# A change to a kernel

A Trainium2 kernel in raw Bass. Each change is traced through the code before it is run; then its result is given, and at the end why.

## The inputs

From the reference program:

~~~python
kernel_name = 'mk_seq_preln_d2_jaxref_r4_5b9f25'
~~~

The reference program's inputs, by name, type and shape:

~~~text
L0_attn_x: float32 [2, 2048, 256]
L0_attn_norm_w: float32 [256]
L0_attn_norm_b: float32 [256]
L0_attn_W_in: float32 [256, 1024]
L0_attn_conv_w: float32 [512, 1, 4]
L0_attn_conv_b: float32 [512]
L0_attn_W_x: float32 [512, 96]
L0_attn_W_dt: float32 [64, 512]
L0_attn_b_dt: float32 [512]
L0_attn_A_log: float32 [512, 16]
L0_attn_D: float32 [512]
L0_attn_W_out: float32 [512, 256]
L0_ffn_sim_matrix: float32 [256, 16]
L0_ffn_gates: float32 [16]
L0_ffn_q_proj: float32 [16, 256, 64]
L0_ffn_k_proj: float32 [16, 256, 64]
L0_ffn_v_proj: float32 [16, 256, 64]
L0_ffn_o_proj: float32 [16, 64, 256]
L1_attn_Wq: float32 [256, 256]
L1_attn_bq: float32 [256]
L1_attn_Wk: float32 [64, 256]
L1_attn_bk: float32 [64]
L1_attn_Wv: float32 [64, 256]
L1_attn_bv: float32 [64]
L1_attn_Wo: float32 [256, 256]
L1_attn_bo: float32 [256]
L1_ffn_q_proj_w: float32 [128, 256]
L1_ffn_router_w: float32 [48, 128]
L1_ffn_aux_keys: float32 [1024, 128]
L1_ffn_aux_values: float32 [1024, 256]
L1_ffn_reliability_mask: float32 [1024]
L1_ffn_unc_w1: float32 [64, 256]
L1_ffn_unc_b1: float32 [64]
L1_ffn_unc_w2: float32 [1, 64]
L1_ffn_unc_b2: float32 [1]
L1_ffn_gate_w1: float32 []
L1_ffn_gate_bias: float32 []
~~~

## The kernel

This version passes the check below. Parts that the changes do not touch are left out, as marked.

~~~python
import numpy as np
import concourse.bass as bass
from concourse import mybir
from contextlib import ExitStack
FP32 = mybir.dt.float32
BF16 = mybir.dt.bfloat16
ALU = mybir.AluOpType
ACT = mybir.ActivationFunctionType
AXIS_X = mybir.AxisListType.X
ds = bass.ds
B, L, D = 2, 2048, 256
T = B * L
TILE = 128
NT = T // TILE
CH = 512
TPC = CH // TILE
NCH = T // CH
CPB = L // CH
KD = D // 128
DI, DTR, NS, KC = 512, 64, 16, 4
NDI = DI // 128
EPS = 1e-5
class Chain:
    def __init__(self, eng, sem, base=0):
        self.eng, self.sem, self.base, self.n = eng, sem, base, 0
    def mark(self, ins):
        ins.then_inc(self.sem, 1)
        self.n += 1
    def wait(self):
        self.eng.wait_ge(self.sem, self.base + self.n)
    def step(self, ins):
        self.mark(ins)
        self.wait()
# ... lines 34 to 37 left out
    def sb(self, name, shape, dt=FP32):
        return self.enter_context(self.nc.sbuf_tensor(f"{self.name}_{name}", shape, dt))
    def ps(self, name, shape, dt=FP32):
        return self.enter_context(self.nc.psum_tensor(f"{self.name}_{name}", shape, dt))
    def sem(self, name):
        self.sems.append(self.nc.alloc_semaphore(f"{self.name}_{name}"))
        return self.sems[-1]
# ... lines 45 to 64 left out
CHUNK_LN_MARKS = TPC + 6 + TPC
def at_least(eng, sem, value):
    if not isinstance(value, int) or value > 0:
        eng.wait_ge(sem, value)
def mamba_front(nc, a):
    with Scope(nc, "front") as s:
        x, xh, xr = (s.sb(n, [128, TPC, D]) for n in ("x", "xh", "xr"))
# ... lines 72 to 93 left out
        half_ready, var_ready, rstd_ready = s.sem("half_ready"), s.sem("var_ready"), s.sem("rstd_ready")
        xh_ready, xr_ready, xn_ready, xnT_psum, xnT_ready = (s.sem(n) for n in (
            "xh_ready", "xr_ready", "xn_ready", "xnT_psum", "xnT_ready"))
# ... lines 97 to 110 left out
        with nc.Block() as block:
# ... lines 112 to 183 left out
            def _(dve):
                LN = CHUNK_LN_MARKS
# ... lines 186 to 331 left out
def selective_scan(nc, a):
# ... lines 333 to 337 left out
    BQ = NS // 4
# ... lines 339 to 346 left out
    with Scope(nc, "scan") as s:
# ... lines 348 to 366 left out
        BC = a["BC"]
# ... lines 368 to 465 left out
                def finish(u):
                    dve.wait_ge(sum_done, 2 * (u + 1) * G_UNIT)
                    dve.wait_ge(g_in[u % 2], (u // 2 + 1) * 16)
                    for m in range(MP):
                        nc.vector.tensor_tensor(g[:, u % 2, m, :], y_acc[:, m, :], g[:, u % 2, m, :], ALU.mult).then_inc(y_ready, 1)
# ... lines 471 to 498 left out
                def add(G, half):
                    u, n = divmod(G, G_UNIT)
                    pe.wait_ge(hc_ready, 4 * G + 2 * (half + 1))
                    if n == 0 and half == 0:
                        at_least(pe, y_ready, u * MP)
                    for i in range(2):
                        tile = 2 * half + i
                        for m in range(MP):
                            last = nc.tensor.matmul(y_acc[:, m, tile * 128:(tile + 1) * 128], hcT[:, G % NHC, tile, m * 128:(m + 1) * 128], ident[:],
                                                    start=(n == 0 and tile == 0), stop=(n == NS - 1 and tile == TPC - 1), is_transpose=True, skip_group_check=True)
                    last.then_inc(sum_done, 1)
# ... lines 510 to 534 left out
NE, HD = 16, 64
QKV = 3 * HD
def expert_front(nc, a):
    with Scope(nc, "moe") as s:
# ... lines 539 to 546 left out
        x1, xh, sq = s.sb("x1", [128, TPC, D]), s.sb("xh", [128, TPC, D]), s.sb("sq", [128, D])
        st, var, rstd = s.sb("st", [128, TPC, 8]), s.sb("var", [128, TPC]), s.sb("rstd", [128, TPC])
        ssq, ssq_clamped, inv_norm = s.sb("ssq", [128, TPC]), s.sb("ssq_clamped", [128, TPC]), s.sb("inv_norm", [128, TPC])
        xT = s.sb("xT", [128, KD, CH])
        logit, gated, active, shifted, expd, rw = (s.sb(n, [128, TPC, NE]) for n in ("logit", "gated", "active", "shifted", "expd", "rw"))
        top, top_idx, top_f = s.sb("top", [128, TPC, 8]), s.sb("top_idx", [128, TPC, 8], mybir.dt.uint32), s.sb("top_f", [128, TPC, 8])
# ... lines 553 to 560 left out
        pX = s.ps("pX", [128, CH])
        pQK = s.ps("pQK", [128, CH])
        w_loaded, y_in, x1_out, rw_out, qk_out, v_out = (s.sem(n) for n in ("w_loaded", "y_in", "x1_out", "rw_out", "qk_out", "v_out"))
        dve_sem, const_set, sim_ready, ssq_ready = (s.sem(n) for n in ("dve_sem", "const_set", "sim_ready", "ssq_ready"))
        x1_psum, x1_ready, var_ready, rstd_ready, xh_ready, norm_ready, inv_ready = (s.sem(n) for n in (
            "x1_psum", "x1_ready", "var_ready", "rstd_ready", "xh_ready", "norm_ready", "inv_ready"))
        xT_psum, xT_ready, lg_psum, lg_read, shift_ready, exp_ready, rw_ready = (s.sem(n) for n in (
            "xT_psum", "xT_ready", "lg_psum", "lg_read", "shift_ready", "exp_ready", "rw_ready"))
# ... lines 569 to 575 left out
        with nc.Block() as block:
# ... lines 577 to 630 left out
            GATE = 10 + 4 * TPC
            MIX = 2 * PAIRS * TPC
            @block.vector
            def _(dve):
                def head(c, base):
                    ch = Chain(dve, dve_sem, base)
                    dve.wait_ge(y_in, (c + 1) * 32)
                    dve.wait_ge(x1_out, c * 16)
                    for j in range(TPC):
                        dve.wait_ge(x1_psum, c * TPC + j + 1)
                        nc.vector.tensor_tensor(x1[:, j, :], pX[:, (j % 2) * D:(j % 2 + 1) * D], xr[:, j, :], ALU.add).then_inc(x1_ready, 1)
                    dve.wait_ge(x1_ready, (c + 1) * TPC)
                    dve.wait_ge(xT_psum, c)
                    dve.wait_ge(norm_ready, c * TPC)
                    chunk_layernorm(nc, ch, x1, xh, st, var, rstd, var_ready, rstd_ready, c + 1)
                    ch.wait()
                    dve.sem_inc(xh_ready, 1)
                    assert ch.n == HEAD, ch.n
# ... lines 649 to 687 left out
                def mix(c, j, base):
                    ch = Chain(dve, dve_sem, base + j * 2 * PAIRS)
                    for e in range(NE):
# ... lines 691 to 695 left out
                        if e < 2:
                            ins = nc.vector.tensor_scalar(dst, src, rw[:, j, e:e + 1], None, ALU.mult)
                        else:
                            dve.wait_ge(dve_sem, ch.base + e - 1)
                            ins = nc.vector.scalar_tensor_tensor(dst, src, rw[:, j, e:e + 1], dst, ALU.mult, ALU.add)
# ... lines 701 to 711 left out
                for k in range(KD):
                    ins = nc.vector.tensor_tensor(sim[:, k, :], sim[:, k, :], sim_inv[:], ALU.mult)
# ... lines 714 to 717 left out
                PER = GATE + MIX + HEAD
# ... lines 719 to 732 left out
            def _(act):
                def head(c):
                    act.wait_ge(xh_ready, c + 1)
                    act.wait_ge(ssq_ready, c)
                    for j in range(TPC):
                        if j:
                            act.wait_ge(norm_ready, c * TPC + j)
                        nc.scalar.activation(sq[:], xh[:, j, :], ACT.Square, accum_out=ssq[:, j:j + 1]).then_inc(norm_ready, 1)
# ... lines 741 to 765 left out
            def _(pe):
# ... lines 767 to 797 left out
                def bank_free(c, n):
                    PER = GATE + MIX + HEAD
# ... lines 800 to 837 left out
def causal_attention(nc, a):
# ... lines 839 to 841 left out
    KO = NE * HD // 128
    with Scope(nc, "causal") as s:
# ... lines 844 to 852 left out
        pS = s.ps("pS", [128, L])
# ... lines 854 to 874 left out
        with nc.Block() as block:
# ... lines 876 to 911 left out
            def _(dve):
                with dve.Fori(0, B) as b:
# ... lines 914 to 934 left out
                    def add(qt):
                        dve.wait_ge(o_psum, b * QT + qt + 1)
                        if qt == 0:
                            dve.wait_ge(x_in, (b + 1) * 16)
                        nc.vector.tensor_tensor(x[:, qt, :], pO[:, 0:D], x[:, qt, :], ALU.add).then_inc(x_ready, 1)
                    def move(qt, g):
                        n = FIRST[qt] + g
                        w = min(GRP, qt + 1 - g * GRP) * 128
                        dve.wait_ge(pT_psum, b * PER_B + n + 1)
                        nc.vector.tensor_copy(probsT[:, bank("p", n), 0:w], pT[:, bank("p", n), 0:w]).then_inc(pT_moved, 1)
# ... lines 945 to 976 left out
            def _(pe):
                with pe.Fori(0, B) as b:
                    def scores(qt):
                        pe.wait_ge(exp_done, b * QT + qt)
                        n = (qt + 1) * 128
                        for k0 in range(0, n, CH):
                            w = min(CH, n - k0)
                            last = nc.tensor.matmul(pS[:, k0:k0 + w], qT[:, qt * 128:(qt + 1) * 128], kT[:, k0:k0 + w], start=True, stop=True)
                        last.then_inc(s_psum, 1)
# ... lines 986 to 993 left out
                    def mixed_transposes(t):
                        pe.wait_ge(mix_ready, b * QT + t + 1)
                        src = mixed[:, t % 2, :, :].rearrange("p e d -> p (e d)")
# ... lines 997 to 1002 left out
                    def outputs(t, m0, m1):
                        for m in range(m0, m1):
# ... lines 1005 to 1008 left out
                            ins = nc.tensor.matmul(pO[:, 0:D], mixedT[:, m, :], w_o[:, m, :], start=(m == 0), stop=(m == KO - 1))
# ... lines 1010 to 1049 left out
NH, NKV, HW = 16, 4, 16
KVD = NKV * HW
def rotary_front(nc, a):
    with Scope(nc, "rot") as s:
# ... lines 1054 to 1061 left out
        x, xh = s.sb("x", [128, 2, TPC, D]), s.sb("xh", [128, TPC, D])
        st, var, rstd = s.sb("st", [128, TPC, 8]), s.sb("var", [128, TPC]), s.sb("rstd", [128, TPC])
        xT = s.sb("xT", [128, 2, KD, CH])
# ... lines 1065 to 1074 left out
             "dve_sem", "half_set", "var_ready", "rstd_ready", "xh_ready", "xT_psum", "xT_ready", "p_psum", "straight_ready",
             "crossed_ready", "q_ready", "part0", "part1", "rest_ready", "part2", "v_psum", "v_ready", "parts_out", "v_out"))
        x_view, v_view = (a[n].rearrange("(n p) d -> p n d", p=128) for n in ("x2", "v1"))
        W = D + KVD
# ... lines 1079 to 1086 left out
        with nc.Block() as block:
# ... lines 1088 to 1095 left out
                def body(c, pair, par, last):
                    if not (isinstance(c, int) and c + 2 >= NCH):
                        sp.wait_ge(xh_ready, c + 1)
                        sp.dma_start(x[:, par, :, :], x_view[:, ds((c + 2) * TPC, TPC), :]).then_inc(x_in[par], 16)
                    sp.wait_ge(v_ready, (c + 1) * TPC)
                    sp.dma_start(v_view[:, ds(c * TPC, TPC), :], v[:]).then_inc(v_out, 16)
                    for i, done in enumerate((part0, part1, part2)):
                        sp.wait_ge(done, (c + 1) * NPC)
                        q_dst = a["q_parts"][i, :, ds(c * CH, CH)].rearrange("(m p) t -> p m t", p=128)
                        sp.dma_start(q_dst, part[i][:, 0:NQ, :]).then_inc(parts_out, 16)
                        sp.dma_start(a["k_parts"][i, :, ds(c * CH, CH)], part[i][0:KVD, NQ, :]).then_inc(parts_out, 16)
# ... lines 1107 to 1110 left out
            def _(pool):
# ... lines 1112 to 1116 left out
                def add(c):
                    for m, r in enumerate(ROWS):
                        pool.wait_ge(crossed_ready, c * NPC + m + 1)
                        pool.wait_ge(rest_ready, c * NPC)
                        nc.gpsimd.tensor_tensor(q[0:r, m, :], straight[0:r, m, :], crossed[0:r, m, :], ALU.add).then_inc(q_ready, 1)
# ... lines 1122 to 1127 left out
            def _(dve):
                LN = CHUNK_LN_MARKS
# ... lines 1130 to 1169 left out
                def body(c, pair, par, last):
                    if not last:
                        move_in(c + 1, 1 - par)
                    act.wait_ge(parts_out, c * 16 * NOUT)
                    for m, r in enumerate(ROWS):
                        act.wait_ge(q_ready, c * NPC + m + 1)
                        nc.scalar.activation(part[0][0:r, m, :], q[0:r, m, :], ACT.Copy).then_inc(part0, 1)
                    for m, r in enumerate(ROWS):
                        act.wait_ge(rest_ready, c * NPC + m + 1)
                        nc.scalar.activation(part[1][0:r, m, :], rest[0:r, m, :], ACT.Copy).then_inc(part1, 1)
                every_chunk(act, body)
            @block.tensor
            def _(pe):
# ... lines 1183 to 1191 left out
                def body(c, pair, par, last):
                    pe.wait_ge(xT_ready, (c + 1) * KD)
                    for m, r in enumerate(ROWS):
                        for w, done in enumerate((straight_ready, crossed_ready)):
# ... lines 1196 to 1200 left out
                            for k in range(KD):
                                ins = nc.tensor.matmul(pP[0:r, n % 4, :], w_qk[:, k, w * W + m * 128:w * W + m * 128 + r], xT[:, par, k, :], start=(k == 0), stop=(k == KD - 1))
# ... lines 1203 to 1206 left out
                    for j in range(TPC):
                        for k in range(KD):
                            ins = nc.tensor.matmul(pV[:, j * KVD:(j + 1) * KVD], xT[:, par, k, j * 128:(j + 1) * 128], w_v[:, k, :], start=(k == 0), stop=(k == KD - 1))
# ... lines 1210 to 1212 left out
def full_attention(nc, a):
    G = NH // NKV
    QC = L // CH
# ... lines 1216 to 1250 left out
    with Scope(nc, "attn") as s:
# ... lines 1252 to 1263 left out
        ctx = s.sb("ctx", [128, 4, G, HW])
# ... lines 1265 to 1285 left out
        with nc.Block() as block:
            @block.sync
            def _(sp):
                def load_k(bg, par, tile, rows, k0, n, sem):
                    b, g = bg // NKV, bg % NKV
                    for row, part in rows:
                        src = a["k_parts"][part, ds(g * HW, HW), ds(b * L + k0, n)]
# ... lines 1293 to 1296 left out
                def load_q(bg, qc, rows):
                    b, g = bg // NKV, bg % NKV
                    for row, part in rows:
                        src = a["q_parts"][part, ds(g * G * HW, G * HW), ds(b * L + qc * CH, CH)].rearrange("(h r) t -> r h t", h=G)
# ... lines 1301 to 1337 left out
            def _(pool):
# ... lines 1339 to 1352 left out
                def split(u, h):
# ... lines 1354 to 1356 left out
                    nc.gpsimd.tensor_tensor(peak_parts[:, h, :, 0], peak[:, h, :], zero[:], ALU.add).then_inc(split_sem, 1)
# ... lines 1358 to 1369 left out
            def _(act):
                def move_row(u, qc, h):
                    act.wait_ge(row_psum, u * G + h + 1)
                    nc.scalar.activation(q[PEAK:PEAK + PARTS, qc, h, :], pE[PEAK:PEAK + PARTS, h if isinstance(u, int) and u == 0 and h < G - 1 else bank(("row", h)), :], ACT.Copy).then_inc(row_moved, 1)
                def move_sums(u):
                    act.wait_ge(pv_done, (u + 1) * KT)
                    at_least(act, out_psum, u)
                    nc.scalar.activation(o_rows[:], pA[:], ACT.Copy).then_inc(o_moved, 1)
                def move_out(u, slot):
                    act.wait_ge(out_psum, u + 1)
                    at_least(act, ctx_ready, u)
                    nc.scalar.activation(o_cols[:], pE[:, slot, :], ACT.Copy).then_inc(out_moved, 1)
                for h in range(G - 1):
                    move_row(0, 0, h)
                def body(bg, pair, par, first, last):
                    for qc in range(QC):
                        u = bg * QC + qc
                        start, end = first and qc == 0, last and qc == QC - 1
                        for kt in range(KT):
                            for item in step_items(kt):
                                if gone(item, start, end):
                                    continue
                                if item[0] == "e":
# ... lines 1393 to 1396 left out
                                    nc.scalar.activation(probs[:, kt % 4, h, :], pE[:, bank(item), :], ACT.Exp, scale=SCALE).then_inc(exp_done, 1)
# ... lines 1398 to 1408 left out
            def _(dve):
# ... lines 1410 to 1417 left out
                def take_out(u):
                    dve.wait_ge(out_moved, u + 1)
                    heads = o_cols[:].rearrange("p (j h d) -> p j h d", j=4, h=G)
                    nc.vector.reciprocal(inv[:], heads[:, :, :, HW]).then_inc(inv_ready, 1)
                    dve.wait_ge(inv_ready, u + 1)
                    at_least(dve, ctx_out, u * 16)
                    nc.vector.tensor_tensor(ctx[:], heads[:, :, :, 0:HW], inv[:].unsqueeze(3).broadcast_to([128, 4, G, HW]), ALU.mult).then_inc(ctx_ready, 1)
# ... lines 1425 to 1429 left out
                def body(bg, pair, par, first, last):
                    for qc in range(QC):
                        u = bg * QC + qc
                        start, end = first and qc == 0, last and qc == QC - 1
                        for kt in range(KT):
                            if kt == OUT_KT + 1 and not start:
                                take_out(u - 1)
                            if not end:
                                take_max(2 * kt, u + 1)
                                take_max(2 * kt + 1, u + 1)
                    if last:
                        take_out(NB * QC - 1)
                every_bg(dve, body)
            @block.tensor
            def _(pe):
# ... lines 1445 to 1487 left out
                def body(bg, pair, par, first, last):
                    for qc in range(QC):
                        u = bg * QC + qc
                        start, end = first and qc == 0, last and qc == QC - 1
                        npar, nqc = par if qc < QC - 1 else 1 - par, (qc + 1) % QC
# ... lines 1493 to 1505 left out
                        def both_maxima(kt):
                            if kt == 0:
                                pe.wait_ge(q_in[nqc], (bg + (1 if qc < QC - 1 else 2)) * 16 * len(Q_ROWS))
                                if qc == QC - 1:
                                    pe.wait_ge(kmax_in[npar], (pair + (1 if par == 0 else 2)) * 16 * len(K_MAX))
                                    pe.wait_ge(kexp_in[npar], (pair + (1 if par == 0 else 2)) * 16 * (len(K_LOW) + len(K_HIGH)))
                            maxima(2 * kt, u + 1, nqc, npar)
                            maxima(2 * kt + 1, u + 1, nqc, npar)
                        for kt in range(KT):
# ... lines 1515 to 1526 left out
                            if kt == LAG:
                                pe.wait_ge(v_in[par], (pair + 1) * 16)
# ... lines 1529 to 1536 left out
        s.clear()
BOT, RD, NK, TOP, UH = 128, 48, 1024, 8, 64
def key_lookup(nc, a):
    KV = NK // 128
    GONE = -3.0e38
    with Scope(nc, "look") as s:
        ident, ones, mhalf = s.sb("ident", [128, 128]), s.sb("ones", [128, 128]), s.sb("mhalf", [128, TPC])
        w_o, b_o = s.sb("w_o", [128, KD, D]), s.sb("b_o", [128, D])
        w_q, w_r = s.sb("w_q", [128, KD, BOT]), s.sb("w_r", [128, RD])
# ... lines 1546 to 1552 stand in the diff
        st, var, rstd, st_h = s.sb("st", [128, TPC, 8]), s.sb("var", [128, TPC]), s.sb("rstd", [128, TPC]), s.sb("st_h", [128, TPC, 6])
# ... lines 1554 to 1560 stand in the diff
        mean_v, var_v, tmp_v, logv, gate = (s.sb(n, [128, NT]) for n in ("mean_v", "var_v", "tmp_v", "logv", "gate"))
        logsum = s.sb("logsum", [128, 1])
        result = s.sb("result", [128, 2, TPC, D])
        pS = s.ps("pS", [128, 2, NK])
        pT = s.ps("pT", [128, 2, CH])
# ... lines 1566 to 1593 stand in the diff
                two = lambda n: a[n].rearrange("(k p) n -> p k n", p=128)
                for dst, src in ((ident[:], a["ident"]), (w_r[:], a["w_r"]), (keysT[:], a["keysT"]), (rk[RD:RD + 1, :], a["reliability"]),
                                 (w_o[:], two("w_ho")), (b_o[:], a["b_ho"].broadcast_to([128, D])), (w_q[:], two("w_fq")),
                                 (w_u1[:], two("w_u1")), (b_u1[:], a["b_u1"]), (w_u2[:], a["w_u2"]),
                                 (scalars[:, 0:1], a["unc_b2"].broadcast_to([128, 1])), (scalars[:, 1:2], a["gate_w1"].broadcast_to([128, 1])),
                                 (scalars[:, 2:3], a["gate_bias"].broadcast_to([128, 1])), (values[:], two("values"))):
                    sp.dma_start(dst, src).then_inc(w_in, 16)
                with sp.Fori(0, NCH) as c:
                    sp.wait_ge(x3_ready, c * TPC)
                    sp.dma_start(ctx[:], ctx_view[:, ds(c * TPC, TPC), :]).then_inc(c_in, 16)
                    sp.dma_start(x2[:], x2_view[:, ds(c * TPC, TPC), :]).then_inc(c_in, 16)
                with sp.Fori(0, NCH // 2) as pair:
# ... lines 1606 to 1611 left out
            @block.gpsimd
            def _(pool):
                nc.gpsimd.memset(mhalf[:], -0.5).then_inc(const_set, 1)
                nc.gpsimd.memset(ones[:], 1.0).then_inc(const_set, 1)
                nc.gpsimd.memset(rq[:], 1.0).then_inc(const_set, 1)
                pool.wait_ge(const_set, 3)
                pool.wait_ge(w_in, 16 * NW)
                with pool.Fori(0, NCH) as c:
                    pool.wait_ge(c_in, (c + 1) * 32)
# ... lines 1621 to 1638 stand in the diff
                    assert ch.n == CHUNK_LN_MARKS
                def keep(c, base):
                    ch = Chain(dve, dve_sem, base)
                    ch.mark(nc.vector.tensor_tensor(sum_all[:, ds(c * TPC, TPC), :], x3[:], xh[:], ALU.add))
                    for j in range(TPC):
# ... lines 1644 to 1701 stand in the diff
                ch.step(nc.vector.tensor_tensor(var_v[:], ve, vo, ALU.add))
                ch.mark(nc.vector.tensor_tensor(tmp_v[:], tmp_v[:], tmp_v[:], ALU.mult))
                ch.step(nc.vector.tensor_scalar(var_v[:], var_v[:], 1.0 / D, None, ALU.mult))
                nc.vector.scalar_tensor_tensor(var_v[:], tmp_v[:], 0.25, var_v[:], ALU.mult, ALU.add).then_inc(var_all, 1)
                dve.wait_ge(lsum_psum, 1)
                ch.step(nc.vector.tensor_scalar(logsum[:], pX[:, 0:1], 1.0 / T, 1e-6, ALU.mult, ALU.add))
                ch.step(nc.vector.reciprocal(logsum[:], logsum[:]))
                ch.step(nc.vector.tensor_scalar(logv[:], logv[:], logsum[:, 0:1], 0.5, ALU.mult, ALU.mult))
                dve.wait_ge(unc_ready, 1)
                ch.step(nc.vector.scalar_tensor_tensor(gate[:], gate[:], 2.5, logv[:], ALU.mult, ALU.add))
                nc.vector.tensor_scalar(gate[:], gate[:], 0.0, 5.0, ALU.max, ALU.min).then_inc(unc_ready, 1)
                dve.wait_ge(gate_ready, 1)
                dve.wait_ge(look_ready, NT)
                with dve.Fori(0, NCH // 2) as pair:
                    for par in range(2):
                        c = pair * 2 + par
                        dve.wait_ge(out_done[par], pair * 16)
                        for j in range(TPC):
                            n = c * TPC + j
# ... lines 1721 to 1772 stand in the diff
                nc.scalar.activation(gate[:], learned_all[:], ACT.Sigmoid, bias=scalars[:, 0:1]).then_inc(unc_ready, 1)
                act.wait_ge(unc_ready, 2)
# ... lines 1775 to 1841 stand in the diff
                for i in range(2):
                    nc.tensor.matmul((pX, pL)[i][0:RD, :], w_r[:], keysT[:, i * CH:(i + 1) * CH], start=True, stop=True).then_inc(rk_psum, 1)
                flip_ctx(0)
                pe.wait_ge(rk_moved, 2)
# ... lines 1846 to 1882 stand in the diff
def build_program(nc, inputs, out):
    a = dict(inputs)
    a["out"] = out
    for name, shape, dt in (("xr", (T, D), FP32), ("uT", (DI, T), FP32), ("gT", (DI, T), FP32), ("dT", (DI, T), FP32),
                            ("BC", (2 * NS, T), FP32), ("yT", (DI, T), FP32),
                            ("x1", (T, D), FP32), ("rw", (T, NE), FP32), ("qkT", (2 * HD, T), FP32), ("v0", (T, HD), FP32),
                            ("x2", (T, D), FP32), ("q_parts", (3, D, T), BF16), ("k_parts", (3, KVD, T), BF16), ("v1", (T, KVD), FP32),
                            ("ctx", (T, D), FP32)):
        a[name] = nc.dram_tensor(f"mid_{name}", shape, dt, kind="Internal").ap()
# ... lines 1892 to 1944 left out
~~~

## The check

Each version is built for the chip and then run in the instruction-level simulator with its race detector on. The run must end, and the outputs must be finite and agree with the reference within bounds. A version can fail by a data race, a semaphore race, a deadlock, NaN or inf, wrong values, a read of memory that it has not written, or a refusal by the build. The simulator fills memory that was never written with NaN and refuses most reads of bytes that still belong to an earlier tile.

## Change 1, to the kernel above

~~~diff
--- before.py
+++ after.py
@@ -1546,7 +1546,7 @@
         keysT, values = s.sb("keysT", [128, NK]), s.sb("values", [128, KV, D])
         w_u1, b_u1, w_u2 = s.sb("w_u1", [128, KD, UH]), s.sb("b_u1", [UH, 1]), s.sb("w_u2", [UH, 1])
         scalars = s.sb("scalars", [128, 3])
-        rk, rq = s.sb("rk", [RD + 1, NK]), s.sb("rq", [64, CH])
+        rk, rq = s.sb("rk", [RD + 1, NK]), s.sb("rq", [64, 2, CH])
         ctx, x2 = s.sb("ctx", [128, TPC, D]), s.sb("x2", [128, TPC, D])
         ctxT, xT = s.sb("ctxT", [128, KD, CH]), s.sb("xT", [128, KD, CH])
         x3, xh = s.sb("x3", [128, TPC, D]), s.sb("xh", [128, TPC, D])
@@ -1554,7 +1554,7 @@
         query, h1 = s.sb("query", [BOT, CH]), s.sb("h1", [UH, CH])
         top, ntop = s.sb("top", [128, 2, TOP]), s.sb("ntop", [128, 2])
         left, expd, weight = s.sb("left", [128, NK]), s.sb("expd", [128, 2, NK]), s.sb("weight", [128, 2, NK])
-        wsum, winv = s.sb("wsum", [128, 2]), s.sb("winv", [128, 2])
+        wsum, winv = s.sb("wsum", [128, 2]), s.sb("winv", [128, NT])
         weightT = s.sb("weightT", [128, KV, TILE])
         sum_all, look_all = s.sb("sum_all", [128, NT, D]), s.sb("look_all", [128, NT, D])
         stats_all, learned_all = s.sb("stats_all", [128, NT, 6]), s.sb("learned_all", [128, NT])
@@ -1566,28 +1566,18 @@
         pL, pX = s.ps("pL", [128, CH]), s.ps("pX", [128, CH])
         w_in = s.sem("w_in")
         c_in = s.sem("c_in")
-        (dve_sem, const_set, biased, var_ready, rstd_ready, xh_ready, t_psum, t_moved, x_psum, x_read, x3_ready,
-         query_ready, rq_ready, h1_ready, s_psum, ntop_ready, exp_ready, weight_ready, look_psum, look_ready, s_free) = (s.sem(n) for n in (
-             "dve_sem", "const_set", "biased", "var_ready", "rstd_ready", "xh_ready", "t_psum", "t_moved", "x_psum", "x_read", "x3_ready",
-             "query_ready", "rq_ready", "h1_ready", "s_psum", "ntop_ready", "exp_ready", "weight_ready", "look_psum", "look_ready", "s_free"))
+        dve_sem, const_set, biased, var_ready, rstd_ready = (s.sem(n) for n in ("dve_sem", "const_set", "biased", "var_ready", "rstd_ready"))
+        ctx_psum, xh_psum, wt_psum, ctx_moved, xh_moved, wt_moved = (s.sem(n) for n in ("ctx_psum", "xh_psum", "wt_psum", "ctx_moved", "xh_moved", "wt_moved"))
+        x3_psum, query_psum, rq_psum, h1_psum, learn_psum = (s.sem(n) for n in ("x3_psum", "query_psum", "rq_psum", "h1_psum", "learn_psum"))
+        x3_ready, xh_ready, query_ready, rq_ready, h1_ready = (s.sem(n) for n in ("x3_ready", "xh_ready", "query_ready", "rq_ready", "h1_ready"))
+        s_psum, ntop_ready, left_ready, exp_ready, weight_ready, look_psum, look_ready = (s.sem(n) for n in (
+            "s_psum", "ntop_ready", "left_ready", "exp_ready", "weight_ready", "look_psum", "look_ready"))
         rk_psum, rk_moved, logv_ready, lsum_ready, lsum_psum, learn_ready, unc_ready, gate_ready, var_all = (s.sem(n) for n in (
             "rk_psum", "rk_moved", "logv_ready", "lsum_ready", "lsum_psum", "learn_ready", "unc_ready", "gate_ready", "var_all"))
         out_ready, winv_ready = s.sem("out_ready"), s.sem("winv_ready")
         out_done = [s.sem("out_even"), s.sem("out_odd")]
         ctx_view, x2_view, out_view = (a[n].rearrange("(n p) d -> p n d", p=128) for n in ("ctx", "x2", "out"))
         NW = 14
-        TPER = TPC + 2
-        XPER = 6
-        def t_use(c, what):
-            if isinstance(c, int) and c == 0 and what in ("ctx", "xh"):
-                return 0 if what == "ctx" else 1
-            if what in ("ctx", "xh"):
-                body = (c - 1) * TPER + 2
-                return body + (0 if what == "ctx" else 3)
-            body = c * TPER + 2
-            if isinstance(c, int) and c == NCH - 1:
-                return body + what
-            return body + (1, 2, 4, 5)[what]
         with nc.Block() as block:
             @block.sync
             def _(sp):
@@ -1621,18 +1611,20 @@
                     nc.gpsimd.tensor_tensor(x2[:], x2[:], b_o[:].unsqueeze(1).broadcast_to([128, TPC, D]), ALU.add).then_inc(biased, 1)
                     pool.wait_ge(var_ready, c + 1)
                     nc.gpsimd.tensor_tensor(rstd[:], var[:], mhalf[:], ALU.pow).then_inc(rstd_ready, 1)
-            HEAD = CHUNK_LN_MARKS + TPC + 2
-            TILE_MARKS = 3
+            KEEP_MARKS = TPC + 2
+            TILE_MARKS = 2
             @block.vector
             def _(dve):
-                def head(c, base):
+                def add(c, hlf):
+                    if hlf == 0:
+                        dve.wait_ge(biased, c + 1)
+                    dve.wait_ge(x3_psum, c * 2 + hlf + 1)
+                    for j in (2 * hlf, 2 * hlf + 1):
+                        nc.vector.tensor_tensor(x3[:, j, :], pX[:, (j % 2) * D:(j % 2 + 1) * D], x2[:, j, :], ALU.add).then_inc(x3_ready, 1)
+                def normalize(c, base):
                     ch = Chain(dve, dve_sem, base)
-                    dve.wait_ge(biased, c + 1)
-                    for j in range(TPC):
-                        dve.wait_ge(x_psum, c * XPER + j // 2 + 1)
-                        nc.vector.tensor_tensor(x3[:, j, :], pX[:, (j % 2) * D:(j % 2 + 1) * D], x2[:, j, :], ALU.add).then_inc(x3_ready, 1)
                     dve.wait_ge(x3_ready, (c + 1) * TPC)
-                    dve.wait_ge(t_psum, t_use(c, "ctx") + 1)
+                    at_least(dve, xh_psum, c)
                     chunk_layernorm(nc, ch, x3, xh, st, var, rstd, var_ready, rstd_ready, c + 1)
                     ch.wait()
                     dve.sem_inc(xh_ready, 1)
@@ -1644,58 +1636,77 @@
                         ch.mark(nc.vector.bn_stats(st_h[:, j, :], xh[:, j, :]))
                     ch.wait()
                     ch.step(nc.vector.tensor_scalar(stats_all[:, ds(c * TPC, TPC), :], st_h[:], 1.0, None, ALU.mult))
-                    assert ch.n == HEAD - CHUNK_LN_MARKS, ch.n
+                    assert ch.n == KEEP_MARKS, ch.n
                 def learned(c):
-                    dve.wait_ge(x_psum, (c + 1) * XPER)
+                    dve.wait_ge(learn_psum, c + 1)
                     nc.vector.tensor_scalar(learned_all[:, ds(c * TPC, TPC)], pX[:, 0:TPC], 1.0, None, ALU.mult).then_inc(learn_ready, 1)
-                def choose(c, j, base):
+                def choose(n, b, base):
                     ch = Chain(dve, dve_sem, base)
-                    n, b = c * TPC + j, j % 2
                     dve.wait_ge(s_psum, n + 1)
                     nc.vector.memset(wsum[:, b:b + 1], 0.0).then_inc(dve_sem, 1)
                     ch.n += 1
                     ch.step(nc.vector.max(top[:, b, :], pS[:, b, :]))
                     nc.vector.tensor_scalar(ntop[:, b:b + 1], top[:, b, 0:1], -1.0, None, ALU.mult).then_inc(ntop_ready, 1)
-                    ch.mark(nc.vector.match_replace(out=left[:], in_to_replace=top[:, b, :], in_values=pS[:, b, :], imm_value=GONE))
-                    ch.wait()
-                    dve.sem_inc(s_free, 1)
+                    nc.vector.match_replace(out=left[:], in_to_replace=top[:, b, :], in_values=pS[:, b, :], imm_value=GONE).then_inc(left_ready, 1)
+                    dve.wait_ge(left_ready, n + 1)
+                    at_least(dve, wt_psum, n - 1)
                     dve.wait_ge(exp_ready, n + 1)
                     nc.vector.scalar_tensor_tensor(weight[:, b, :], left[:], GONE, expd[:, b, :], ALU.is_equal, ALU.mult, accum_out=wsum[:, b:b + 1]).then_inc(weight_ready, 1)
+                    dve.wait_ge(weight_ready, n + 1)
+                    nc.vector.reciprocal(winv[:, ds(n, 1)], wsum[:, b:b + 1]).then_inc(winv_ready, 1)
                     assert ch.n == TILE_MARKS
-                def finish(c, j):
-                    n, b = c * TPC + j, j % 2
-                    dve.wait_ge(weight_ready, n + 1)
-                    nc.vector.reciprocal(winv[:, b:b + 1], wsum[:, b:b + 1]).then_inc(winv_ready, 1)
+                def finish(n, b):
                     dve.wait_ge(winv_ready, n + 1)
                     dve.wait_ge(look_psum, n + 1)
-                    nc.vector.tensor_scalar(look_all[:, ds(n, 1), :], pL[:, 0:D], winv[:, b:b + 1], None, ALU.mult).then_inc(look_ready, 1)
+                    nc.vector.tensor_scalar(look_all[:, ds(n, 1), :], pL[:, b * D:(b + 1) * D], winv[:, ds(n, 1)], None, ALU.mult).then_inc(look_ready, 1)
                 dve.wait_ge(w_in, 16 * NW)
                 for i in range(2):
                     dve.wait_ge(rk_psum, i + 1)
                     nc.vector.tensor_copy(rk[0:RD, i * CH:(i + 1) * CH], (pX, pL)[i][0:RD, :]).then_inc(rk_moved, 1)
-                head(0, 0)
-                keep(0, CHUNK_LN_MARKS)
+                marks = 0
+                add(0, 0)
+                add(0, 1)
+                normalize(0, marks)
+                keep(0, marks + CHUNK_LN_MARKS)
+                marks += CHUNK_LN_MARKS + KEEP_MARKS
+                choose(0, 0, marks)
+                add(1, 0)
+                add(1, 1)
+                normalize(1, marks + TILE_MARKS)
+                choose(1, 1, marks + TILE_MARKS + CHUNK_LN_MARKS)
                 learned(0)
-                PER = HEAD + TPC * TILE_MARKS
-                def body(c, more, base):
-                    choose(c, 0, base)
-                    choose(c, 1, base + TILE_MARKS)
-                    finish(c, 0)
-                    if more:
-                        head(c + 1, base + 2 * TILE_MARKS)
+                marks += 2 * TILE_MARKS + CHUNK_LN_MARKS
+                PER = CHUNK_LN_MARKS + KEEP_MARKS + TPC * TILE_MARKS
+                def body(c, ahead, base):
+                    n = c * TPC
+                    choose(n + 2, 0, base)
+                    finish(n, 0)
+                    choose(n + 3, 1, base + TILE_MARKS)
+                    finish(n + 1, 1)
+                    base = base + 2 * TILE_MARKS
+                    if ahead:
+                        keep(c + 1, base)
+                        choose(n + 4, 0, base + KEEP_MARKS)
+                        base = base + KEEP_MARKS + TILE_MARKS
+                    if ahead == 2:
+                        add(c + 2, 0)
+                    finish(n + 2, 0)
+                    if ahead == 2:
+                        add(c + 2, 1)
+                        normalize(c + 2, base)
                         base = base + CHUNK_LN_MARKS
-                    choose(c, 2, base + 2 * TILE_MARKS)
-                    finish(c, 1)
-                    choose(c, 3, base + 3 * TILE_MARKS)
-                    finish(c, 2)
-                    finish(c, 3)
-                    if more:
+                    if ahead:
+                        choose(n + 5, 1, base)
+                        base = base + TILE_MARKS
+                    finish(n + 3, 1)
+                    if ahead:
                         learned(c + 1)
-                        keep(c + 1, base + 4 * TILE_MARKS)
-                with dve.Fori(0, NCH - 1) as c:
-                    body(c, True, HEAD + c * PER)
-                body(NCH - 1, False, HEAD + (NCH - 1) * PER)
-                ch = Chain(dve, dve_sem, HEAD + (NCH - 1) * PER + TPC * TILE_MARKS)
+                    return base
+                with dve.Fori(0, NCH - 2) as c:
+                    body(c, 2, marks + c * PER)
+                marks = body(NCH - 2, 1, marks + (NCH - 2) * PER)
+                marks = body(NCH - 1, 0, marks)
+                ch = Chain(dve, dve_sem, marks)
                 ch.wait()
                 me, mo, ve, vo = (stats_all[:, :, k] for k in (1, 4, 2, 5))
                 ch.mark(nc.vector.tensor_tensor(tmp_v[:], me, mo, ALU.subtract))
@@ -1721,52 +1732,70 @@
                             nc.vector.scalar_tensor_tensor(result[:, par, j, :], look_all[:, ds(n, 1), :], gate[:, ds(n, 1)], sum_all[:, ds(n, 1), :], ALU.mult, ALU.add).then_inc(out_ready, 1)
             @block.scalar
             def _(act):
-                def move(c, what, dst):
-                    n = t_use(c, what)
-                    act.wait_ge(t_psum, n + 1)
+                def move(arrived, moved, n, dst):
+                    act.wait_ge(arrived, n + 1)
                     for k in range(2):
                         ins = nc.scalar.activation(dst(k), pT[:, k, :], ACT.Copy)
-                    ins.then_inc(t_moved, 1)
-                def head(c):
-                    act.wait_ge(x_psum, c * XPER + 3)
+                    ins.then_inc(moved, 1)
+                def move_ctx(c):
+                    move(ctx_psum, ctx_moved, c, lambda k: ctxT[:, k, :])
+                def move_xh(c):
+                    at_least(act, h1_psum, c)
+                    move(xh_psum, xh_moved, c, lambda k: xT[:, k, :])
+                def move_weights(n):
+                    at_least(act, look_psum, n)
+                    move(wt_psum, wt_moved, n, lambda k: weightT[:, 4 * k:4 * k + 4, :])
+                def move_query(c):
+                    act.wait_ge(query_psum, c + 1)
                     nc.scalar.activation(query[:], pX[:], ACT.Copy).then_inc(query_ready, 1)
-                def tail(c):
-                    act.wait_ge(x_psum, c * XPER + 4)
-                    nc.scalar.activation(rq[0:RD, :], pX[0:RD, :], ACT.Copy, scale=float(RD) ** -0.5).then_inc(rq_ready, 1)
-                    act.wait_ge(x_psum, c * XPER + 5)
+                def move_rq(c, par):
+                    act.wait_ge(rq_psum, c + 1)
+                    at_least(act, s_psum, (c - 1) * TPC)
+                    nc.scalar.activation(rq[0:RD, par, :], pX[0:RD, :], ACT.Copy, scale=float(RD) ** -0.5).then_inc(rq_ready, 1)
+                def hidden(c):
+                    act.wait_ge(h1_psum, c + 1)
+                    at_least(act, learn_psum, c)
                     nc.scalar.activation(h1[:], pX[0:UH, :], ACT.Gelu, bias=b_u1[:, 0:1]).then_inc(h1_ready, 1)
-                def expo(c, j):
-                    n, b = c * TPC + j, j % 2
+                def expo(n, b):
                     act.wait_ge(ntop_ready, n + 1)
-                    act.wait_ge(dve_done_scores, n + 1)
+                    at_least(act, weight_ready, n - 1)
                     nc.scalar.activation(expd[:, b, :], pS[:, b, :], ACT.Exp, bias=ntop[:, b:b + 1]).then_inc(exp_ready, 1)
-                dve_done_scores = s_free
                 act.wait_ge(w_in, 16 * NW)
                 act.wait_ge(const_set, 3)
-                move(0, "ctx", lambda k: ctxT[:, k, :])
-                move(0, "xh", lambda k: xT[:, k, :])
-                head(0)
-                tail(0)
-                wT = lambda k: weightT[:, 4 * k:4 * k + 4, :]
-                def body(c, more):
-                    expo(c, 0)
-                    if more:
-                        move(c + 1, "ctx", lambda k: ctxT[:, k, :])
-                    expo(c, 1)
-                    move(c, 0, wT)
-                    move(c, 1, wT)
-                    expo(c, 2)
-                    if more:
-                        move(c + 1, "xh", lambda k: xT[:, k, :])
-                        head(c + 1)
-                    expo(c, 3)
-                    move(c, 2, wT)
-                    move(c, 3, wT)
-                    if more:
-                        tail(c + 1)
-                with act.Fori(0, NCH - 1) as c:
-                    body(c, True)
-                body(NCH - 1, False)
+                move_ctx(0)
+                move_xh(0)
+                move_query(0)
+                move_rq(0, 0)
+                hidden(0)
+                move_ctx(1)
+                expo(0, 0)
+                expo(1, 1)
+                def body(c, ahead, npar):
+                    n = c * TPC
+                    move_weights(n)
+                    expo(n + 2, 0)
+                    if ahead:
+                        move_xh(c + 1)
+                        move_query(c + 1)
+                    move_weights(n + 1)
+                    if ahead:
+                        move_rq(c + 1, npar)
+                    expo(n + 3, 1)
+                    if ahead == 2:
+                        move_ctx(c + 2)
+                    if ahead:
+                        hidden(c + 1)
+                    move_weights(n + 2)
+                    if ahead:
+                        expo(n + 4, 0)
+                    move_weights(n + 3)
+                    if ahead:
+                        expo(n + 5, 1)
+                with act.Fori(0, NCH // 2 - 1) as pair:
+                    for par in range(2):
+                        body(pair * 2 + par, 2, 1 - par)
+                body(NCH - 2, 1, 1)
+                body(NCH - 1, 0, 0)
                 act.wait_ge(var_all, 1)
                 nc.scalar.activation(logv[:], var_v[:], ACT.Ln, bias=1.0, accum_out=tmp_v[:, 0:1]).then_inc(lsum_ready, 1)
                 act.wait_ge(learn_ready, NCH)
@@ -1775,67 +1804,61 @@
                 nc.scalar.activation(gate[:], gate[:], ACT.Sigmoid, bias=scalars[:, 2:3], scale=scalars[:, 1:2]).then_inc(gate_ready, 1)
             @block.tensor
             def _(pe):
-                def flip(c, what, src):
-                    n = t_use(c, what)
-                    pe.wait_ge(t_moved, n)
+                def flip(src, arrived):
                     for i in range(8):
                         last = nc.tensor.transpose(pT[:, i // 4, (i % 4) * 128:(i % 4 + 1) * 128], src(i // 4, i % 4), ident[:])
-                    last.then_inc(t_psum, 1)
+                    last.then_inc(arrived, 1)
                 def flip_ctx(c):
                     pe.wait_ge(c_in, (c + 1) * 32)
-                    flip(c, "ctx", lambda k, j: ctx[:, j, k * 128:(k + 1) * 128])
+                    flip(lambda k, j: ctx[:, j, k * 128:(k + 1) * 128], ctx_psum)
+                def flip_xh(c):
+                    pe.wait_ge(xh_ready, c + 1)
+                    flip(lambda k, j: xh[:, j, k * 128:(k + 1) * 128], xh_psum)
+                def flip_weights(n, b):
+                    pe.wait_ge(weight_ready, n + 1)
+                    flip(lambda k, i: weight[:, b, (4 * k + i) * 128:(4 * k + i + 1) * 128], wt_psum)
                 def x3_pair(c, hlf):
                     if hlf == 0:
-                        pe.wait_ge(t_moved, t_use(c, "ctx") + 1)
-                        pe.wait_ge(learn_ready, c)
+                        pe.wait_ge(ctx_moved, c + 1)
+                        at_least(pe, h1_ready, c)
                     else:
                         pe.wait_ge(x3_ready, c * TPC + 2)
                     for j in (2 * hlf, 2 * hlf + 1):
                         for k in range(KD):
                             last = nc.tensor.matmul(pX[:, (j % 2) * D:(j % 2 + 1) * D], ctxT[:, k, j * 128:(j + 1) * 128], w_o[:, k, :], start=(k == 0), stop=(k == KD - 1))
-                    last.then_inc(x_psum, 1)
-                def flip_xh(c):
-                    pe.wait_ge(xh_ready, c + 1)
-                    flip(c, "xh", lambda k, j: xh[:, j, k * 128:(k + 1) * 128])
-                def project(c):
-                    pe.wait_ge(t_moved, t_use(c, "xh") + 1)
-                    pe.wait_ge(x3_ready, (c + 1) * TPC)
+                    last.then_inc(x3_psum, 1)
+                def project(c, x3_left):
+                    pe.wait_ge(xh_moved, c + 1)
+                    pe.wait_ge(x3_ready, x3_left)
+                    at_least(pe, learn_ready, c)
                     for k in range(KD):
                         last = nc.tensor.matmul(pX[:], w_q[:, k, :], xT[:, k, :], start=(k == 0), stop=(k == KD - 1))
-                    last.then_inc(x_psum, 1)
+                    last.then_inc(query_psum, 1)
                 def route(c):
                     pe.wait_ge(query_ready, c + 1)
-                    nc.tensor.matmul(pX[0:RD, :], w_r[:], query[:], start=True, stop=True).then_inc(x_psum, 1)
+                    nc.tensor.matmul(pX[0:RD, :], w_r[:], query[:], start=True, stop=True).then_inc(rq_psum, 1)
+                def widen(c):
                     pe.wait_ge(rq_ready, c + 1)
                     for k in range(KD):
                         last = nc.tensor.matmul(pX[0:UH, :], w_u1[:, k, :], xT[:, k, :], start=(k == 0), stop=(k == KD - 1))
-                    last.then_inc(x_psum, 1)
-                def learn(c):
+                    last.then_inc(h1_psum, 1)
+                def learn(c, x3_left):
                     pe.wait_ge(h1_ready, c + 1)
+                    pe.wait_ge(x3_ready, x3_left)
                     for j in range(TPC):
                         last = nc.tensor.matmul(pX[:, j:j + 1], h1[:, j * 128:(j + 1) * 128], w_u2[:], start=True, stop=True)
-                    last.then_inc(x_psum, 1)
-                def scores(c, j):
-                    n, b = c * TPC + j, j % 2
-                    if j >= 2:
-                        pe.wait_ge(exp_ready, n - 1)
-                    else:
-                        pe.wait_ge(exp_ready, c * TPC)
-                        pe.wait_ge(rq_ready, c + 1)
+                    last.then_inc(learn_psum, 1)
+                def scores(n, b, cpar, j):
+                    at_least(pe, exp_ready, n - 1)
+                    at_least(pe, left_ready, n - 1)
                     for i in range(NK // CH):
-                        last = nc.tensor.matmul(pS[:, b, i * CH:(i + 1) * CH], rq[0:RD + 1, j * 128:(j + 1) * 128], rk[:, i * CH:(i + 1) * CH], start=True, stop=True)
+                        last = nc.tensor.matmul(pS[:, b, i * CH:(i + 1) * CH], rq[0:RD + 1, cpar, j * 128:(j + 1) * 128], rk[:, i * CH:(i + 1) * CH], start=True, stop=True)
                     last.then_inc(s_psum, 1)
-                def flip_weights(c, j):
-                    n, b = c * TPC + j, j % 2
-                    pe.wait_ge(weight_ready, n + 1)
-                    pe.wait_ge(look_psum, n)
-                    flip(c, j, lambda k, i: weight[:, b, (4 * k + i) * 128:(4 * k + i + 1) * 128])
-                def lookup(c, j):
-                    n = c * TPC + j
-                    pe.wait_ge(t_moved, t_use(c, j) + 1)
-                    pe.wait_ge(look_ready, n)
+                def lookup(n, b):
+                    pe.wait_ge(wt_moved, n + 1)
+                    at_least(pe, look_ready, n - 1)
                     for k in range(KV):
-                        last = nc.tensor.matmul(pL[:, 0:D], weightT[:, k, :], values[:, k, :], start=(k == 0), stop=(k == KV - 1))
+                        last = nc.tensor.matmul(pL[:, b * D:(b + 1) * D], weightT[:, k, :], values[:, k, :], start=(k == 0), stop=(k == KV - 1))
                     last.then_inc(look_psum, 1)
                 pe.wait_ge(w_in, 16 * NW)
                 pe.wait_ge(const_set, 3)
@@ -1846,37 +1869,64 @@
                 x3_pair(0, 0)
                 x3_pair(0, 1)
                 flip_xh(0)
-                project(0)
+                project(0, TPC)
                 route(0)
-                learn(0)
-                def body(c, more):
-                    scores(c, 0)
-                    scores(c, 1)
-                    if more:
-                        flip_ctx(c + 1)
-                        x3_pair(c + 1, 0)
-                    flip_weights(c, 0)
-                    scores(c, 2)
-                    lookup(c, 0)
-                    if more:
-                        x3_pair(c + 1, 1)
-                    flip_weights(c, 1)
-                    scores(c, 3)
-                    lookup(c, 1)
-                    if more:
+                widen(0)
+                pe.wait_ge(xh_moved, 1)
+                flip_ctx(1)
+                scores(0, 0, 0, 0)
+                x3_pair(1, 0)
+                scores(1, 1, 0, 1)
+                x3_pair(1, 1)
+                learn(0, 2 * TPC)
+                def body(c, ahead, cpar):
+                    n = c * TPC
+                    at_least(pe, wt_moved, n)
+                    if isinstance(c, int) and c == 0:
+                        pe.wait_ge(ctx_moved, 2)
+                    flip_weights(n, 0)
+                    scores(n + 2, 0, cpar, 2)
+                    if ahead:
+                        pe.wait_ge(wt_moved, n + 1)
                         flip_xh(c + 1)
-                        project(c + 1)
-                    flip_weights(c, 2)
-                    lookup(c, 2)
-                    flip_weights(c, 3)
-                    if more:
+                    lookup(n, 0)
+                    if ahead:
+                        project(c + 1, (c + 2) * TPC)
+                        pe.wait_ge(xh_moved, c + 2)
+                    else:
+                        pe.wait_ge(wt_moved, n + 1)
+                    flip_weights(n + 1, 1)
+                    scores(n + 3, 1, cpar, 3)
+                    if ahead:
                         route(c + 1)
-                    lookup(c, 3)
-                    if more:
-                        learn(c + 1)
-                with pe.Fori(0, NCH - 1) as c:
-                    body(c, True)
-                body(NCH - 1, False)
+                    pe.wait_ge(wt_moved, n + 2)
+                    if ahead == 2:
+                        flip_ctx(c + 2)
+                    lookup(n + 1, 1)
+                    if ahead:
+                        widen(c + 1)
+                    if ahead == 2:
+                        pe.wait_ge(ctx_moved, c + 3)
+                    flip_weights(n + 2, 0)
+                    if ahead:
+                        scores(n + 4, 0, 1 - cpar, 0)
+                    if ahead == 2:
+                        x3_pair(c + 2, 0)
+                    lookup(n + 2, 0)
+                    if ahead == 2:
+                        x3_pair(c + 2, 1)
+                    pe.wait_ge(wt_moved, n + 3)
+                    flip_weights(n + 3, 1)
+                    if ahead:
+                        scores(n + 5, 1, 1 - cpar, 1)
+                    lookup(n + 3, 1)
+                    if ahead:
+                        learn(c + 1, (c + 1 + ahead) * TPC)
+                with pe.Fori(0, NCH // 2 - 1) as pair:
+                    for par in range(2):
+                        body(pair * 2 + par, 2, par)
+                body(NCH - 2, 1, 0)
+                body(NCH - 1, 0, 1)
                 pe.wait_ge(lsum_ready, 1)
                 nc.tensor.matmul(pX[:, 0:1], ones[:], tmp_v[:, 0:1], start=True, stop=True).then_inc(lsum_psum, 1)
         s.clear()
~~~

### Trace

1. The hunks, in order.
 - `rq` becomes `[64, 2, CH]`.
 - `winv` becomes `[128, NT]`.
 - The shared `t_psum`/`t_moved`/`x_psum`, `s_free` and `t_use` give way to one semaphore per use, and `left_ready` is added.
 - DVE: `head` splits into `add` and `normalize`, `TILE_MARKS` becomes 2, the reciprocal moves into `choose`, `finish` reads `pL[:, b * D:(b + 1) * D]`, and the loop runs two chunks ahead.
 - ACT: new order. `expo` drops its wait on `dve_done_scores`, and `rq` is written by parity.
 - PE: new order on `pT`, `pX` and `pS`. `lookup` alternates halves of `pL`, with `at_least(pe, look_ready, n - 1)`.

2. Sizes. `rq` grows by 2 KiB per partition and `winv` by 120 bytes, which is small. PSUM is unchanged: `pS` 4 banks, `pT` 2, `pL` 1, `pX` 1, eight in all. `nc.gpsimd.memset(rq[:], 1.0)` covers both parities, so row 48 holds ones before `const_set` reaches 3. `rq[0:RD + 1, cpar, ...]` is a plain slice.

3. Does the `dve_sem` arithmetic hold? `CHUNK_LN_MARKS` is 14, `keep` marks 1+4+1 = 6, and `choose` marks 2. In the prologue `normalize(0)` ends at 14, `keep` at 20, `choose(0)` at 22, `normalize(1)` at 36 and `choose(1)` at 38; `marks` is 20+18 = 38. A full body adds 4+6+2+14+2 = 28 = `PER`. Body 6 adds 14 and body 7 adds 4, both returned. The count closes.

4. Is `pX` reused safely? Its order is `project`, `route`, `widen`, `x3_pair(c+2)`, `learn(c+1)`.
 - `project(c+1)` waits for `x3_ready` (c+2)*4 and `learn_ready` c+1.
 - `route` waits for `query_ready`, and `widen` for `rq_ready`.
 - `x3_pair(c+2, 0)` waits for `h1_ready` c+2, and the second half for the two adds.
 - `learn` waits for `x3_ready` (c+1+ahead)*4, which is 12 at c=0 and 32 at c=6.
 
 Each previous reader is finished, so this closes.

5. `pT`: `flip` lost its own wait, so each caller must supply one. `flip_weights(n)` follows `wt_moved` n. At c=0 its predecessor is `flip_ctx(1)`, and `x3_pair(1, 0)` already waited for `ctx_moved` 2. `flip_xh` follows `wt_moved` n+1, `flip_weights(n+1)` follows `xh_moved` c+2, `flip_ctx` follows `wt_moved` n+2, `flip_weights(n+2)` follows `ctx_moved` c+3, and the last follows `wt_moved` n+3. This closes.

6. SBUF reuse.
 - `rq[par]` is rewritten after `s_psum` reaches (c-1)*4, so chunk c-2 has been scored.
 - `xT` waits for `h1_psum` c, `h1` for `learn_psum` c, and `weightT` for `look_psum` n.
 - `ctxT` is safe because `flip_ctx(c+2)` is issued after both `x3_pair(c+1)` halves; the Trainium skill's TensorE page says matmuls complete in program order.
 - `weight[b]` waits for `wt_psum` n-1, and `expd[b]` for `weight_ready` n-1.
 - `left` follows `weight_ready` n in the preceding `choose`.
 - `add(c+2)` overwrites `x3` after `keep(c+1)` has waited, and `xh` waits for `xh_psum` c+2.
 
 All close.

7. Can the three orders lock? The middle trip c=3 has n=12. PE `scores(14)` needs `exp_ready` 13 and `left_ready` 13, from earlier bodies. ACT `move_weights(12)` needs `look_psum` 12, also earlier. `lookup(12)` then frees `finish(12)`. `scores(15)` needs 14 of each. `expo(15)` needs `choose(15)`, which follows `finish(12)`. `scores(16)` needs 15, and `x3_pair(5, 0)` needs `hidden(4)`, which ACT runs before `move_weights(14)`. `x3_pair(5, 1)` needs `add(5, 0)`, which DVE runs after `choose(16)` and before `finish(14)`. `learn(4)` needs `x3_ready` 24, from `add(5, 1)`. No cycle appears. The prologue also runs: `choose(0)` needs `expo(0)`, which follows `move_ctx(1)`, and `flip_ctx(1)` precedes `scores(0)`. On the last trip (`ahead` 0) only four tiles drain.

8. A register-valued wait: in the loop, `lookup(n, 0)` at pair 0 has n = 0 as an expression, so `at_least` does not skip it and asks `wait_ge(look_ready, -1)`. A signed comparison passes at once; an unsigned one would hang. The printed lines do not settle how the builder treats it, so it stays a risk and not a finding. Other subtractions in the loop use n+2 or more and stay positive.

9. `pS`: do ACT and DVE share it now? After `ntop` is marked, `match_replace(... in_values=pS[:, b, :] ...)` starts on DVE. On ACT, `act.wait_ge(ntop_ready, n + 1)` is followed by `weight_ready` n-1 and then `nc.scalar.activation(expd[:, b, :], pS[:, b, :], ACT.Exp, ...)`. The removed line was `act.wait_ge(dve_done_scores, n + 1)`, met by `s_free` after `match_replace`. `left_ready` is awaited only by DVE and by PE in `scores(n+2)`, never by ACT for tile n. Nothing orders the two reads, and each covers the same two banks on 128 partitions. For n=0 the exp becomes ready exactly when `match_replace` is issued. The Trainium skill's PSUM page says two engines on one bank and quadrant at once raise `PSUM_COLLISION`, reads against reads included. The bytes themselves are not racing, since PE waits for both readers.

10. `pL`: are its halves separate banks? `pL` is `[128, CH]` in FP32, 2 KiB, one bank. `finish(0)` reads columns 0 to 255 after `look_psum` 1. `lookup(1)` writes columns 256 to 511 after `wt_moved` 2 and `look_ready` 0, so it does not wait for `finish(0)`. `weight_ready` 2 comes from `choose(1)`, issued before `finish(0)`, and `scores(3)` asks only for `left_ready` and `exp_ready` 2. So a PE write and a DVE read of one bank on the same partitions are unordered. The old `pe.wait_ge(look_ready, n)` ordered them. The PSUM page names this pair too, disjoint columns included.

11. Remaining: `winv[:, ds(n, 1)]` has one column per tile and is written before `winv_ready` n+1. The `wsum[b]` memset for n+2 follows the reciprocal of n on the same queue, with completed waits of later instructions between them. Both close.

12. Weighing. Counts, buffers and progress hold. Two new overlaps on PSUM banks are unordered: `expo` beside `match_replace` on `pS`, met first at tile 0, and `lookup(n+1)` beside `finish(n)` on `pL`. The -1 wait is only possible as a fault. Whether the detector reports bank sharing between two reads, or when no byte is shared, is the main doubt. The forecast is a PSUM bank conflict, with a pass as the near alternative.

Verdict before the run: it fails with a data race (chance of passing: 45 in 100).

### Result

The version failed with a data race.

~~~text
PsumBankConflict: PSUM bank conflict (core 0): Activation READ(look_pS) and the earlier DVE READ(look_pS) both use PSUM bank 0, partitions 0-31, and nothing orders them: the earlier instruction is DVE instruction #3717 and engine Activation is only synchronized with DVE instructions through #3716.
Prior Instruction I-35710 : DVE MatchReplace out=[dt.float32@look_left_set:[[1024, 128], [1, 1024]]] in=[dt.float32@look_top_set:[[16, 128], [1, 8]], dt.float32@look_pS_set:[[2048, 128], [1, 1024]]] imm_value=-3e+38  update:S[look_left_ready]++1
Current Instruction I-36264 : ACT Activation wait:S[look_ntop_ready]>=1 out=[dt.float32@look_expd_set:[[2048, 128], [1, 1024]]] in=[dt.float32@look_pS_set:[[2048, 128], [1, 1024]], dt.float32@look_ntop_set:[[2, 128], [1, 1]], 1, 0] func=ActivationFunctionType.Exp  update:S[look_exp_ready]++1
~~~

## Trying a fix

Step 9 found it: DVE #3717 is `match_replace`; Activation is synchronized only through #3716, likely the `ntop` write, and both read bank 0. `expo` must wait for `left_ready`, which that read raises. Step 10's `pL` pair is the same slip, so `lookup` gets `look_ready` n back.

~~~diff
--- before.py
+++ after.py
@@ -1759,4 +1759,5 @@
                 def expo(n, b):
                     act.wait_ge(ntop_ready, n + 1)
+                    act.wait_ge(left_ready, n + 1)
                     at_least(act, weight_ready, n - 1)
                     nc.scalar.activation(expd[:, b, :], pS[:, b, :], ACT.Exp, bias=ntop[:, b:b + 1]).then_inc(exp_ready, 1)
@@ -1857,5 +1858,5 @@
                 def lookup(n, b):
                     pe.wait_ge(wt_moved, n + 1)
-                    at_least(pe, look_ready, n - 1)
+                    at_least(pe, look_ready, n)
                     for k in range(KV):
                         last = nc.tensor.matmul(pL[:, b * D:(b + 1) * D], weightT[:, k, :], values[:, k, :], start=(k == 0), stop=(k == KV - 1))
~~~

Each pair now has a completed read before the next access. `match_replace` needs nothing from `expo` of its tile, so that wait cannot lock. `lookup(n + 1)` now needs `finish(n)`, which follows `choose(n + 2)`; `scores(n + 2)` and `lookup(n)` are issued earlier on PE, so the orders still close, on the last trips too. The -1 wait also becomes 0. The main risk is a second fault in the reordered `pX` or `pT` uses, though their waits trace cleanly. Chance of passing: 88 in 100.

The patched version passed the check.

The patch cures the reported fault: `expo` starts only after `match_replace` completes. The simulator passed it; it was not run on a chip. The pass proves neither edit alone, and no message named the `pL` pair. The patch gives up the overlap of `expo` with `match_replace` and of `lookup(n + 1)` with `finish(n)`, so alternating halves of `pL` no longer lets the next lookup start early.

## Why change 1 failed

The deciding rule is in the Trainium skill's PSUM page: two engines may not touch one bank and quadrant at once, reads against reads included. Before change 1, `act.wait_ge(dve_done_scores, n + 1)`, met by `s_free`, kept the two reads of `pS` apart.

A chip would be harmed where the reads overlap in time: that page gives a `PSUM_COLLISION` error and mostly wrong data (not run).

The trace in hindsight. Step 9 decided it.

Step 8 is false in "Other subtractions in the loop use n+2 or more and stay positive". In the failing version `lookup(n + 1, 1)` subtracts from n+1, so at n = 0 it asks `look_ready` 0, and `move_rq(c + 1, npar)` asks `s_psum` 0 at c = 0.

The result settles that the checker objects to two unordered reads of one bank. The pair in `pS` shares its bytes, so disjoint columns, as in step 10, stay untested. The patched version mends that `pL` pair and turns the -1 wait of step 8 into 0, so the pass does not settle how either would have fared alone.

To carry over. When a semaphore that marked the end of a PSUM access is removed or renamed, check that every access by another engine to the same bank and quadrant, reads included, is still ordered against that one, by a wait of its own or through other waits.
